# A change to a kernel

A Trainium2 kernel in raw Bass for eight cores. Each change is traced through the code before it is run; then its result is given, and at the end why.

## The inputs

From the reference program:

~~~python
kernel_name = 'mk_recurrent_d1_jaxref_2048_e7dc9e'
def setup_inputs(seed: int = 0):
    np.random.seed(seed)
    _w = jnp.asarray
    def _L0_attn_setup():
        import jax, jax.numpy as jnp
        import numpy as np
        import math
        DIM = 2048
        NUM_HEADS = 32
        HEAD_DIM = DIM // NUM_HEADS
        SEQ_LEN = 2048
        BATCH = 2
        ROPE_BASE = 10000.0
        def apply_rope(inputs, positions):
            head_dim = inputs.shape[-1]
            fraction = 2.0 * jnp.arange(head_dim // 2, dtype=inputs.dtype) / head_dim
            timescale = ROPE_BASE ** fraction
            sinusoid = positions[:, None] / timescale[None, None, :]
            sinusoid = sinusoid[..., None]
            sin = jnp.sin(sinusoid)
            cos = jnp.cos(sinusoid)
            first, second = jnp.split(inputs, 2, axis=-1)
            return jnp.concatenate([first * cos - second * sin, second * cos + first * sin], axis=-1)
        key = jax.random.key(seed)
        ks = jax.random.split(key, 9)
        s = 0.02
        inp = {'x': jax.random.normal(ks[0], (BATCH, SEQ_LEN, DIM), dtype=jnp.float32), 'wq_w': jax.random.normal(ks[1], (DIM, DIM), dtype=jnp.float32) * s, 'wq_b': jnp.zeros((DIM,), dtype=jnp.float32), 'wk_w': jax.random.normal(ks[2], (DIM, DIM), dtype=jnp.float32) * s, 'wk_b': jnp.zeros((DIM,), dtype=jnp.float32), 'wv_w': jax.random.normal(ks[3], (DIM, DIM), dtype=jnp.float32) * s, 'wv_b': jnp.zeros((DIM,), dtype=jnp.float32), 'wo_w': jax.random.normal(ks[4], (DIM, DIM), dtype=jnp.float32) * s, 'wo_b': jnp.zeros((DIM,), dtype=jnp.float32)}
        return inp
    _L0_attn_in = _L0_attn_setup()
    def _L0_ffn_setup():
        import jax, jax.numpy as jnp
        import numpy as np
        EPS = 1e-08
        def _quantize(w):
            gamma = jnp.mean(jnp.abs(w))
            return jnp.clip(jnp.round(w / (gamma + EPS)), -1.0, 1.0)
        def _bitlinear(x, w):
            return jnp.matmul(x, _quantize(w).T)
        key = jax.random.key(seed)
        k1, k2, k3, k4 = jax.random.split(key, 4)
        d, h = (2048, 5632)
        x = jax.random.normal(k1, (4, 2048, d), dtype=jnp.float32)
        w1 = jax.random.normal(k2, (h, d), dtype=jnp.float32)
        w2 = jax.random.normal(k3, (h, d), dtype=jnp.float32)
        w3 = jax.random.normal(k4, (d, h), dtype=jnp.float32)
        return {'x': x, 'w1': w1, 'w2': w2, 'w3': w3}
    _L0_ffn_in = _L0_ffn_setup()
    _d = {
        "L0_attn_x": _L0_attn_in["x"],
        "L0_attn_wq_w": _L0_attn_in["wq_w"],
        "L0_attn_wq_b": _L0_attn_in["wq_b"],
        "L0_attn_wk_w": _L0_attn_in["wk_w"],
        "L0_attn_wk_b": _L0_attn_in["wk_b"],
        "L0_attn_wv_w": _L0_attn_in["wv_w"],
        "L0_attn_wv_b": _L0_attn_in["wv_b"],
        "L0_attn_wo_w": _L0_attn_in["wo_w"],
        "L0_attn_wo_b": _L0_attn_in["wo_b"],
        "L0_ffn_w1": _L0_ffn_in["w1"],
        "L0_ffn_w2": _L0_ffn_in["w2"],
        "L0_ffn_w3": _L0_ffn_in["w3"],
    }
    _x0 = _d["L0_attn_x"]
    _d["L0_attn_x"] = jax.random.normal(jax.random.fold_in(jax.random.key(seed), 1), (8, 2048, 2048), dtype=_x0.dtype)
    del _x0
    return _d
~~~

## The kernel

This version passes the check below. Parts that the changes do not touch are left out, as marked.

~~~python
import contextlib
import math
import numpy as np
import ml_dtypes
import concourse.bass as bass
import concourse.mybir as mybir
from concourse.bass_utils import run_bass_kernel_spmd
F32 = mybir.dt.float32
BF16 = mybir.dt.bfloat16
AF = mybir.ActivationFunctionType
ALU = mybir.AluOpType
AX = mybir.AxisListType
class Cfg:
    def __init__(self, L=2048, NH=32, H=5632):
        self.L = L
        self.NH = NH
        self.HD = 64
        self.D = NH * self.HD
        self.H = H
        self.LT = L // 128
        self.DT = self.D // 128
        self.HT = H // 128
        self.OC = self.D // 512
        self.QB = L // 512
def build_nc(cfg: Cfg):
    L, D, H, NH = cfg.L, cfg.D, cfg.H, cfg.NH
    LT, DT, HT, OC, QB = cfg.LT, cfg.DT, cfg.HT, cfg.OC, cfg.QB
    NPR = NH // 2
    NSG = NPR // 4
    HH = HT // 2
    nc = bass.Bass("TRN2", target_bir_lowering=False, detect_race_conditions=False)
    es = contextlib.ExitStack()
    x_in = nc.dram_tensor("x", [L, D], F32, kind="ExternalInput")
    wqk = nc.dram_tensor("wqk", [NPR * 128, DT * 256], F32, kind="ExternalInput")
    wv = nc.dram_tensor("wv", [OC * 128, DT * 512], F32, kind="ExternalInput")
    wo = nc.dram_tensor("wo", [OC * 128, DT * 512], F32, kind="ExternalInput")
    w1 = nc.dram_tensor("w1", [H, D], F32, kind="ExternalInput")
    w2 = nc.dram_tensor("w2", [H, D], F32, kind="ExternalInput")
    w3 = nc.dram_tensor("w3", [H, D], F32, kind="ExternalInput")
    bqk_c = nc.dram_tensor("bqk", [128, 2 * NPR], F32, kind="ExternalInput")
    bv_c = nc.dram_tensor("bv", [1, D], F32, kind="ExternalInput")
    bo_c = nc.dram_tensor("bo", [1, D], F32, kind="ExternalInput")
    tab_c = nc.dram_tensor("tab_c", [NPR * 128, 2 * L], BF16, kind="ExternalInput")
    cst_c = nc.dram_tensor("cst_c", [128, 320], BF16, kind="ExternalInput")
    sel_c = nc.dram_tensor("sel_c", [128, 2], F32, kind="ExternalInput")
    out_t = nc.dram_tensor("out", [L, D], F32, kind="ExternalOutput")
    ctx_sc = nc.dram_tensor("ctx_sc", [D, L], BF16, kind="Internal")
    s_sc = nc.dram_tensor("s_sc", [L, D], BF16, kind="Internal")
    hid_sc = nc.dram_tensor("hid_sc", [LT * 128, HT * 128], BF16, kind="Internal")
    def SEM(n):
        return es.enter_context(nc.semaphore(n))
    TOP = nc.sbuf_top
    X_SZ = DT * L * 2
    V_SZ = 4 * LT * 192 * 2
    O_XNT = (TOP - (X_SZ + 2 * V_SZ + 94208)) // 64 * 64
    O_V0 = O_XNT + X_SZ
    O_V1 = O_V0 + V_SZ
    O_WQK = O_V1 + V_SZ
    O_WV = O_WQK + 16384
    O_QK = O_WV + 16384
    O_ROPE = O_QK + 16384
    O_TAB = O_ROPE + 12288
    O_EXP = O_TAB + 8192
    O_CS = O_EXP + 6144
    O_R = O_CS + 4096
    O_CTX = O_R + 2048
    O_GAM = O_CTX + 4096
    assert O_GAM + 8192 <= TOP
    nc.sbuf_top = O_XNT
    def SB(n, sh, dt):
        return es.enter_context(nc.sbuf_tensor(n, sh, dt))
    def AT(n, sh, dt, off):
        return nc.alloc_sbuf_tensor_at(n, sh, dt, offset=off)
# ... lines 74 to 76 left out
    bvb = SB("bvb", [128, 512], BF16)
# ... lines 78 to 80 left out
    nm, nx, lnx, selx, mex = small[:, 12:16], small[:, 16:18], small[:, 18:19], small[:, 20:22], small[:, 22:24]
    negm = [small[:, 24:26], small[:, 26:28]]
# ... lines 83 to 86 left out
    XNT = AT("XNT", [128, DT * L], BF16, O_XNT)
    V = [AT("V0", [128, 4 * LT * 192], BF16, O_V0), AT("V1", [128, 4 * LT * 192], BF16, O_V1)]
# ... lines 89 to 91 left out
    Wqk = [AT(f"Wqk{i}", [128, DT * 256], BF16, O_WQK + 8192 * i) for i in range(2)]
    Wv = AT("Wv", [128, DT * 512], BF16, O_WV)
    qT = [AT(f"qT{i}", [128, L], BF16, O_QK + 8192 * i) for i in range(2)]
    kT = [AT(f"kT{i}", [128, L], BF16, O_QK + 8192 * i + 4096) for i in range(2)]
    qe = [AT(f"qe{i}", [128, 1024], BF16, O_ROPE + 2048 * i) for i in range(2)]
    qs = [AT(f"qs{i}", [128, 1024], BF16, O_ROPE + 4096 + 2048 * i) for i in range(2)]
    sq = [AT(f"sq{i}", [128, 1024], BF16, O_ROPE + 8192 + 2048 * i) for i in range(2)]
    tab = AT("tab", [128, 2 * L], BF16, O_TAB)
    expb = [AT(f"expb{i}", [128, 1024], BF16, O_EXP + 2048 * i) for i in range(3)]
    cs = AT("cs", [128, 1024], F32, O_CS)
    rr = AT("rr", [128, 512], F32, O_R)
    ctxo = [AT(f"ctxo{i}", [128, 512], BF16, O_CTX + 1024 * i) for i in range(QB)]
    gch = [AT(f"gch{i}", [128, 1024], F32, O_GAM + 4096 * i) for i in range(2)]
    wos = [AT("wo0", [128, DT * 512], BF16, O_WV), AT("wo1", [128, DT * 512], BF16, O_V0)]
# ... lines 106 to 127 left out
    with contextlib.ExitStack() as ps_a:
        sc = [ps_a.enter_context(nc.psum_tensor(f"sc{i}", [128, 1024], F32)) for i in range(2)]
        psc = ps_a.enter_context(nc.psum_tensor("psc", [128, 1024], F32))
        R = [ps_a.enter_context(nc.psum_tensor(f"ring{i}", [128, 512], F32)) for i in range(2)]
    with contextlib.ExitStack() as ps_b:
        pstr = [ps_b.enter_context(nc.psum_tensor(f"pstr{i}", [128, 1024], BF16)) for i in range(4)]
    with contextlib.ExitStack() as ps_c:
        px1 = [ps_c.enter_context(nc.psum_tensor(f"px1_{i}", [128, 512], F32)) for i in range(4)]
        px2 = [ps_c.enter_context(nc.psum_tensor(f"px2_{i}", [128, 512], F32)) for i in range(4)]
    with contextlib.ExitStack() as ps_d:
        po = [ps_d.enter_context(nc.psum_tensor(f"po{i}", [128, 1024], F32)) for i in range(4)]
    d_cst, d_sel, d_bqk = SEM("d_cst"), SEM("d_sel"), SEM("d_bqk")
    d_x = [SEM(f"d_x{i}") for i in range(3)]
    d_tab = SEM("d_tab")
    d_wqk = [SEM("d_wqk0"), SEM("d_wqk1")]
    d_wv, d_bv = SEM("d_wv"), SEM("d_bv")
    d_sw = [SEM("d_swap0"), SEM("d_swap1")]
    d_g = [SEM("d_gamma0"), SEM("d_gamma1")]
    d_ctx = [SEM(f"d_ctx_st{i}") for i in range(QB)]
    d_wo = [SEM("d_wo0"), SEM("d_wo1")]
# ... lines 148 to 160 left out
    p_it = SEM("p_item")
    a_qk, v_ro, g_sq = SEM("a_qk_evicted"), SEM("v_rope"), SEM("g_square")
    v_v, v_nr, v_nx, a_ln, v_sel = SEM("v_v"), SEM("v_norm"), SEM("v_normmax"), SEM("a_lognorm"), SEM("v_sel")
    a_m, v_neg = SEM("a_bound"), SEM("v_bound")
    p_sc, a_ex, v_mk, p_av = SEM("p_scores"), SEM("a_exp"), SEM("v_masked"), SEM("p_context")
    v_cs, a_r, v_cx = SEM("v_ctx_copied"), SEM("a_reciprocal"), SEM("v_ctx")
# ... lines 167 to 172 left out
    STEPS = [(p, qb, kt) for p in range(NPR) for qb in range(QB) for kt in range(4 * qb + 4)]
    NT = len(STEPS)
    SPP = NT // NPR
    NB = NPR * QB
    MK = [0]
    for (p, qb, kt) in STEPS:
        MK.append(MK[-1] + (1 if kt >= 4 * qb else 0))
    BLK_END = {t: p * QB + qb for t, (p, qb, kt) in enumerate(STEPS) if kt == 4 * qb + 3}
    NMM = {"q": DT, "k": DT, "v": DT, "o": DT, "n": 2, "m": 1, "g": 1}
    ITEMS, BANK, PREV = [], [], []
    user = [-1, -1]
    longs = [0]
    def new_item(kind, a, b):
        if NMM[kind] == DT:
            bank = longs[0] % 2
            longs[0] += 1
        else:
            bank = longs[0] % 2
        ITEMS.append((kind, a, b))
        BANK.append(bank)
        PREV.append(user[bank])
        user[bank] = len(ITEMS) - 1
        return len(ITEMS) - 1
    STARTUP = []
    def startup_item(kind, a, b):
        STARTUP.append((kind, a, b, new_item(kind, a, b)))
# ... lines 199 to 213 left out
    startup_item("n", 0, 3)
    startup_item("m", 0, 0)
    CHUNK = [[] for _ in range(NT)]
    ENDS = [[] for _ in range(NT + 8)]
    def place(item, m, t):
        if CHUNK[t] and CHUNK[t][-1][0] == item:
            CHUNK[t][-1] = (item, CHUNK[t][-1][1], m + 1)
        else:
            CHUNK[t].append((item, m, m + 1))
        if m + 1 == NMM[ITEMS[item][0]]:
            ENDS[t].append(item)
    def fill(base, seq, inside, steps):
        tot = DT * len(seq) + sum(NMM[i[0]] for i in inside.values())
        k = 0
        for s in seq:
            item = new_item(*s)
            for m in range(DT):
                place(item, m, base + k * steps // tot)
                k += 1
                if (s, m) in inside:
                    short = new_item(*inside[(s, m)])
                    for mm in range(NMM[inside[(s, m)][0]]):
                        place(short, mm, base + k * steps // tot)
                    k += NMM[inside[(s, m)][0]]
    for p in range(NPR - 1):
        P = p + 1
# ... lines 240 to 246 left out
            fill(p * SPP, qk + [("v", g, vt + j) for j in range(4)], inside, SPP)
        else:
            fill(p * SPP, qk, inside, 27)
            for b, t in ((2, 33), (3, 34)):
                short = new_item("n", P, b)
                place(short, 0, p * SPP + t)
                place(short, 1, p * SPP + t)
# ... lines 254 to 256 left out
    O_IN = 10
# ... lines 258 to 262 left out
    NIT = len(ITEMS)
    IDX = {s: i for i, s in enumerate(ITEMS)}
    ended = [s[3] for s in STARTUP if s[0] != "t"] + [i for ends in ENDS for i in ends] + list(range(
        IDX[("o", 0, O_IN)] if O_IN < LT else IDX[("o", 1, 0)], NIT))
    FIN = {item: i + 1 for i, item in enumerate(ended)}
    assert len(ended) == NIT and len(FIN) == NIT
    QKH = {}
    ORD = {}
# ... lines 271 to 276 left out
        if kind in "qk":
            QKH[4 * a + 2 * (b // 2) + (kind == "k")] = cnt[c]
    ROPE_AT = [[] for _ in range(NT)]
    for p in range(1, NPR):
        for h, s in enumerate((("q", p, 1), ("k", p, 1), ("q", p, 3), ("k", p, 3))):
            t = next(t for t in range(NT) if IDX[s] in ENDS[t])
            ROPE_AT[t + 4].append(4 * p + h)
    SEL_AT = [-1] * NT
    for p in range(1, NPR):
        SEL_AT[(p - 1) * SPP + 37] = p
    NG1 = 2 * HT
    NG = 2 * NG1
    GSTEPS = (NPR - 1) * SPP
    def g_upto(t):
        return min(t, GSTEPS) * NG // GSTEPS
    NW = 2 * HT
    NU = HT * 4
    NP = HT * 4
    NN = 2 * LT
    NK = 2 * NN
    U3 = 4 * (HH + 1)
    def p3_upto(u):
        return max(0, u - U3) * 2 * HT // (NU - U3)
    def gamma_src(j):
        jj = j % NG1
        return (w1, w2)[j // NG1].ap()[(jj // 2) * 128:(jj // 2) * 128 + 128, (jj % 2) * 1024:(jj % 2) * 1024 + 1024]
    def w3_piece(j):
        half, ht, q = j // (2 * HT), (j // 2) % HT, j % 2
        return ht, half * 1024 + q * 512, (w3a, w3b)[half][ht][:, q * 512:(q + 1) * 512]
    def out_slice(n, t):
        return t.ap()[(n % LT) * 128:(n % LT) * 128 + 128, (n // LT) * 1024:(n // LT) * 1024 + 1024]
    def sp_program(e):
        def swap(h):
            s = h % 2
            e.wait_ge(a_qk, QKH[h])
            if h >= 2:
                e.wait_ge(v_ro, 3 * (h - 1))
            for q in range(4):
                e.dma_start(out=qs[s][q * 32:q * 32 + 32, :],
                            in_=qe[s][(q ^ 1) * 32:(q ^ 1) * 32 + 32, :]).then_inc(d_sw[s], 16)
        def tab_load(p):
            if p >= 1:
                e.wait_ge(v_ro, 12 * p)
            e.dma_start(out=tab[:, :], in_=tab_c.ap()[p * 128:(p + 1) * 128, :]).then_inc(d_tab, 16)
        def gamma_load(j):
            if j >= 2:
                e.wait_ge(v_gr, j - 1)
            e.dma_start(out=gch[j % 2][:, :], in_=gamma_src(j)).then_inc(d_g[j % 2], 16)
        def ctx_store(b):
            p, qb = b // QB, b % QB
            e.wait_ge(v_cx, 2 * (b + 1))
            e.dma_start(out=ctx_sc.ap()[p * 128:(p + 1) * 128, qb * 512:(qb + 1) * 512],
                        in_=ctxo[qb][:, :]).then_inc(d_ctx[qb], 16)
        def piece_load(i):
            for qb in range(QB):
                e.wait_ge(d_ctx[qb], 16 * (i + 1))
            e.dma_start(out=piece[i][:, :], in_=ctx_sc.ap()[i * 128:(i + 1) * 128, :]).then_inc(d_pc, 16)
        def s_store(u):
            oc, lt = u // LT, u % LT
            e.wait_ge(v_o, u + 1)
            e.dma_start(out=s_sc.ap()[lt * 128:(lt + 1) * 128, oc * 512:(oc + 1) * 512],
                        in_=stile[u % 4][:, :]).then_inc(d_st[u % 4], 16)
        def w12_load(i):
            if i >= 3:
                e.wait_ge(v_q, 2 * (i - 2))
            e.dma_start(out=stg[i % 3][:, :],
                        in_=(w1, w2)[i % 2].ap()[(i // 2) * 128:(i // 2) * 128 + 128, :]).then_inc(d_stg[i % 3], 16)
        def g3_load(j):
            if j >= 2:
                e.wait_ge(v_g3, j - 1)
            e.dma_start(out=g3[j % 2][:, :], in_=w3.ap()[j * 128:(j + 1) * 128, :]).then_inc(d_g3[j % 2], 16)
        def w3_load(j):
            ht, c0, _ = w3_piece(j)
            if j >= 2:
                e.wait_ge(v_q3, 2 * (j - 1))
            e.dma_start(out=w3s[j % 2][:, :],
                        in_=w3.ap()[ht * 128:(ht + 1) * 128, c0:c0 + 512]).then_inc(d_w3s[j % 2], 16)
        def hid_load(k):
            lt, half = (k // 2) % LT, k % 2
            e.wait_ge(d_hst[lt // 4], 16 * (HH if k == 0 else HT))
            if k < 3:
                e.wait_ge(v_q, 2 * NW)
            else:
                e.wait_ge(p_hc, k - 2)
            e.dma_start(out=hch[k % 3][:, :],
                        in_=hid_sc.ap()[lt * 128:(lt + 1) * 128,
                                        half * HH * 128:(half + 1) * HH * 128]).then_inc(d_hch[k % 3], 16)
        e.dma_start(out=cst[:, :], in_=cst_c.ap()).then_inc(d_cst, 16)
        e.dma_start(out=bqk[:, :], in_=bqk_c.ap()).then_inc(d_bqk, 16)
        e.dma_start(out=sel[:, :], in_=sel_c.ap()).then_inc(d_sel, 16)
        for lt in range(LT):
            if lt >= 3:
                e.wait_ge(v_xc, lt - 2)
            e.dma_start(out=xs[lt % 3][:, :], in_=x_in.ap()[lt * 128:(lt + 1) * 128, :]).then_inc(d_x[lt % 3], 16)
            if lt == 2:
                tab_load(0)
            if lt == 11:
                swap(0)
# ... lines 375 to 377 left out
        tab_load(1)
        gamma_load(0)
        gamma_load(1)
        for t in range(NT + 4):
            if t < NT:
                for item in ENDS[t - 2] if t >= 2 else []:
                    kind, a, b = ITEMS[item]
# ... lines 385 to 389 left out
                for j in range(g_upto(t) + 2, g_upto(t + 1) + 2):
                    if j < NG:
                        gamma_load(j)
                if t == (NPR - 2) * SPP + 36:
                    e.wait_ge(p_av, 2 * SPP * 12)
                    e.wait_ge(p_it, FIN[IDX[("n", NPR - 1, 3)]])
                    e.wait_ge(v_ro, 12 * NPR)
                    for i in range(11):
                        piece_load(i)
                if t == (NPR - 1) * SPP + 2:
                    e.wait_ge(p_av, 2 * SPP * (NPR - 1))
                    w12_load(0)
                    e.wait_ge(v_gr, NG)
                    piece_load(11)
                    piece_load(12)
                    e.wait_ge(p_sc, 2 * SPP * (NPR - 1))
                    piece_load(13)
                if t == (NPR - 1) * SPP + 4:
                    piece_load(14)
            for item in ENDS[t - 1] if t >= 1 else []:
                kind, a, b = ITEMS[item]
                if kind == "o":
                    s_store(a * LT + b)
            if t - 4 in BLK_END and STEPS[t - 4][0] < NPR - 1:
                ctx_store(BLK_END[t - 4])
        e.wait_ge(p_av, 2 * NT)
        w12_load(1)
        for u in range(O_IN, OC * LT):
            s_store(u)
        e.wait_ge(p_it, NIT)
        for i in range(4):
            e.wait_ge(d_st[i], 16 * (OC * LT // 4))
# ... lines 422 to 442 left out
    def act_program(e):
        def evict_qk(item):
            kind, p, lb = ITEMS[item]
            h = 4 * p + 2 * (lb // 2) + (kind == "k")
            c = 2 * p + (kind == "k")
            e.wait_ge(p_it, FIN[item])
            if h >= 2:
                e.wait_ge(v_ro, 3 * (h - 1))
            e.activation(qe[h % 2][:, (lb % 2) * 512:(lb % 2) * 512 + 512], R[BANK[item]][:, :], AF.Identity,
                         bias=bqk[:, c:c + 1]).then_inc(a_qk, 1)
        def log_norm(p):
            e.wait_ge(v_nx, 2 * (p + 1))
            if p >= 1:
                e.wait_ge(v_sel, p)
            e.activation(lnx[:, :], nx[:, 1:2], AF.Ln).then_inc(a_ln, 1)
        def bound(item):
            p = ITEMS[item][1]
            e.wait_ge(p_it, FIN[item])
            if p >= 1:
                e.wait_ge(v_neg, p)
            e.activation(mex[:, :], R[BANK[item]][:, 0:2], AF.Exp).then_inc(a_m, 1)
        def reciprocal(b):
            e.wait_ge(v_cs, b + 1)
            if b >= 1:
                e.wait_ge(v_cx, 2 * b)
            e.activation(rr[0:64, :], cs[64:128, 0:512], AF.Ln, scale=2.0 ** 52).then_inc(a_r, 1)
            e.activation(rr[64:128, :], cs[0:64, 512:1024], AF.Ln, scale=2.0 ** 52).then_inc(a_r, 1)
            e.wait_ge(a_r, 3 * b + 2)
            e.activation(rr[:, :], rr[:, :], AF.Exp, bias=rsc[:, :], scale=-1.0).then_inc(a_r, 1)
        e.preload_act_table_set("sqrt_and_others")
        e.wait_ge(v_ms, 3)
# ... lines 474 to 517 left out
        def hid_store(u):
            ht, lb = u // 4, u % 4
            e.wait_ge(v_hd, u + 1)
            e.dma_start(out=bass.AP(hid_sc, lb * 4 * 128 * HT * 128 + ht * 128,
                                    [[HT * 128, 128], [128 * HT * 128, 4], [1, 128]]),
                        in_=hidb[lb][:, :].rearrange("p (a c) -> p a c", a=4)).then_inc(d_hst[lb], 16)
# ... lines 524 to 533 left out
        def out_load(n):
            e.dma_start(out=xob[:, :], in_=out_slice(n, x_in)).then_inc(d_xob, 16)
            e.dma_start(out=sob[:, :], in_=out_slice(n, s_sc)).then_inc(d_sob, 16)
# ... lines 537 to 556 left out
    def pe_program(e):
        def bank_free(item):
            if PREV[item] >= 0:
                kind = ITEMS[PREV[item]][0]
                sem = {"q": a_qk, "k": a_qk, "v": v_v, "n": v_nr, "m": a_m, "g": v_th, "o": v_o}[kind]
                e.wait_ge(sem, ORD[PREV[item]])
        def run_item(item, m0, m1):
            kind, a, b = ITEMS[item]
            ps = R[BANK[item]]
            if m0 == 0:
                bank_free(item)
                if kind in "qk":
                    if kind == "q" and b == 0:
                        e.wait_ge(d_wqk[a % 2], 16 * (a // 2 + 1))
                    if a == 0:
                        e.wait_ge(a_xnt, 8 * (b + 1))
                elif kind == "v":
                    if b == 0:
                        e.wait_ge(d_wv, 16 * (a + 1))
                    if a == 0:
                        e.wait_ge(a_xnt, 2 * (b + 1))
                elif kind == "n":
                    e.wait_ge(g_sq, 4 * a + 2 * (b // 2) + 2)
                elif kind == "m":
                    e.wait_ge(v_sel, a + 1)
                elif kind == "g":
                    e.wait_ge(v_gs, 2)
                elif kind == "o":
                    if b == 0:
                        e.wait_ge(d_wo[a % 2], 16 * (a // 2 + 1))
                    if a == 0 and b == 0:
                        e.wait_ge(d_pc, 16 * (NPR - 1))
            for m in range(m0, m1):
                first, last = m == 0, m == NMM[kind] - 1
# ... lines 591 to 629 left out
        def scores(t):
            p, qb, kt = STEPS[t]
            off = max(0, kt - 4 * qb) * 128
            if t % SPP == 0:
                e.wait_ge(v_ro, 12 * (p + 1))
                if p == 0:
                    e.wait_ge(a_xnt, 2 * LT)
# ... lines 637 to 643 left out
        def context(t):
# ... lines 645 to 647 left out
            if t % (4 * SPP) == 0:
                e.wait_ge(v_v, LT * (g + 1))
                e.wait_ge(g_ms, 2)
            if kt == 0:
                e.wait_ge(v_cs, p * QB + qb)
            e.wait_ge(a_ex, 2 * (t + 1))
            if kt >= 4 * qb:
                e.wait_ge(v_mk, MK[t + 1])
            for h in range(2):
                c = pl * LT * 192 + kt * 192 + h * 64
                e.matmul(psc[:, h * 512 + off:h * 512 + 512], V[g % 2][:, c:c + 128],
                         expb[t % 3][:, h * 512:h * 512 + 512 - off],
                         start=(kt == 0), stop=(kt == 4 * qb + 3)).then_inc(p_av, 1)
        scores(0)
        scores(1)
# ... lines 663 to 670 left out
        for u in range(NU):
            ht, lb = u // 4, u % 4
            if u == 0:
                e.wait_ge(v_cs, NB)
            if u == 2:
                e.wait_ge(v_o, OC * LT)
            if u == U3 - 4:
# ... lines 678 to 724 left out
    def dve_program(e):
        def stats(lt):
            b = lt % 2
            e.wait_ge(d_x[lt % 3], 16 * (lt // 3 + 1))
            if lt >= 2:
                e.wait_ge(a_sd, lt - 1)
                e.wait_ge(v_xc, lt - 1)
            for j in range(4):
                e.bn_stats(st6[b][:, 6 * j:6 * j + 6], xs[lt % 3][:, j * 512:(j + 1) * 512]).then_inc(v_st, 1)
            e.wait_ge(v_st, 5 * lt + 4)
            e.bn_aggr(mv[b][:, :], st6[b][:, :]).then_inc(v_st, 1)
        def centre(lt):
            b = lt % 2
            e.wait_ge(a_sd, lt + 1)
            e.reciprocal(rstd[b][:, :], std[b][:, :]).then_inc(v_rs, 1)
            e.wait_ge(v_rs, lt + 1)
            if lt >= 2:
                e.wait_ge(p_tr, 2 * (lt - 1))
            e.tensor_scalar(xc[b][:, :], xs[lt % 3][:, :], mv[b][:, 0:1], rstd[b][:, 0:1],
                            ALU.subtract, ALU.mult).then_inc(v_xc, 1)
        def evict_v(item):
            g, lt = ITEMS[item][1], ITEMS[item][2]
            e.wait_ge(p_it, FIN[item])
            if lt == 0:
                e.wait_ge(d_bv, 16 * (g + 1))
                if g == 1:
                    e.wait_ge(p_tr, 2 * LT)
                elif g >= 2:
                    e.wait_ge(p_av, 2 * 4 * SPP * (g - 1))
            e.tensor_tensor(bass.AP(V[g % 2], lt * 192, [[4 * LT * 192, 128], [LT * 192, 4], [128, 2], [1, 64]]),
                            bass.AP(R[BANK[item]], 0, [[512, 128], [128, 4], [64, 2], [1, 64]]),
                            bass.AP(bvb, 0, [[512, 128], [128, 4], [64, 2], [1, 64]]), ALU.add).then_inc(v_v, 1)
        def norm(item):
            p, lb = ITEMS[item][1], ITEMS[item][2]
            e.wait_ge(p_it, FIN[item])
            if p >= 1:
                e.wait_ge(v_nx, 2 * p)
            e.tensor_reduce(nm[:, lb:lb + 1], R[BANK[item]][:, :], AX.X, ALU.max).then_inc(v_nr, 1)
            if lb == 3:
                e.wait_ge(v_nr, 4 * (p + 1))
                e.tensor_reduce(nx[:, 0:1], nm[:, :], AX.X, ALU.max).then_inc(v_nx, 1)
                e.wait_ge(v_nx, 2 * p + 1)
                if p >= 1:
                    e.wait_ge(a_ln, p)
                e.tensor_scalar_max(nx[:, 1:2], nx[:, 0:1], 1e-30).then_inc(v_nx, 1)
        def select(p):
            e.wait_ge(a_ln, p + 1)
            if p >= 1:
                e.wait_ge(p_it, FIN[IDX[("m", p - 1, 0)]])
            else:
                e.wait_ge(d_sel, 16)
            e.tensor_scalar_mul(selx[:, :], sel[:, :], lnx[:, 0:1]).then_inc(v_sel, 1)
        def bound(p):
            e.wait_ge(a_m, p + 1)
            if p >= 2:
                e.wait_ge(a_ex, 2 * SPP * (p - 1))
            e.tensor_scalar_mul(negm[p % 2][:, :], mex[:, :], -0.125).then_inc(v_neg, 1)
        def rope(h):
            p, s = h // 4, h % 2
            c0 = ((h % 4) // 2) * 1024
            dst = (qT, kT)[s][p % 2]
            e.wait_ge(d_sw[s], 64 * (h // 2 + 1))
            e.wait_ge(a_qk, QKH[h])
            if h % 4 == 0:
                e.wait_ge(d_tab, 16 * (p + 1))
                if p >= 2:
                    e.wait_ge(p_sc, 2 * SPP * (p - 1))
                elif p == 1:
                    e.wait_ge(v_xc, LT)
            e.tensor_tensor(qe[s][:, :], qe[s][:, :], tab[:, c0:c0 + 1024], ALU.mult).then_inc(v_ro, 1)
            e.tensor_tensor(qs[s][:, :], qs[s][:, :], tab[:, L + c0:L + c0 + 1024], ALU.mult).then_inc(v_ro, 1)
            e.wait_ge(v_ro, 3 * h + 2)
            if h >= 8:
                e.wait_ge(g_sq, h - 7)
            e.tensor_tensor(dst[:, c0:c0 + 1024], qe[s][:, :], qs[s][:, :], ALU.add).then_inc(v_ro, 1)
        def o_evict(item):
            oc, lt = ITEMS[item][1], ITEMS[item][2]
            u = oc * LT + lt
            e.wait_ge(p_it, FIN[item])
            if u == 0:
                e.wait_ge(d_bo, 16)
                e.wait_ge(p_av, 2 * SPP * (NPR - 2))
            if u >= 4:
                e.wait_ge(d_st[u % 4], 16 * (u // 4))
            e.tensor_tensor(stile[u % 4][:, :], R[BANK[item]][:, :], bob[:, oc * 512:(oc + 1) * 512],
                            ALU.add).then_inc(v_o, 1)
        def w12_quant(i):
            k = i % 2
            e.wait_ge(d_stg[i % 3], 16 * (i // 3 + 1))
            if i >= 4:
                e.wait_ge((p_f1, p_f2)[k], 4 * (i // 2 - 1))
            e.tensor_scalar(wb[i % 4][:, :], stg[i % 3][:, :], nthv[:, k:k + 1], 1.0,
                            ALU.is_ge, ALU.subtract).then_inc(v_q, 1)
            e.wait_ge(v_q, 2 * i + 1)
            e.scalar_tensor_tensor(wb[i % 4][:, :], stg[i % 3][:, :], thv[:, k:k + 1], wb[i % 4][:, :],
                                   ALU.is_gt, ALU.add).then_inc(v_q, 1)
        def w3_quant(j):
            dst = w3_piece(j)[2]
            if j < 2 * HT:
                e.wait_ge(d_w3s[j % 2], 16 * (j // 2 + 1))
            else:
                e.wait_ge(d_w3p[j % 2], 16 * (j // 2 - HT + 1))
            e.tensor_scalar(dst, w3s[j % 2][:, :], nthv[:, 2:3], 1.0,
                            ALU.is_ge, ALU.subtract).then_inc(v_q3, 1)
            e.wait_ge(v_q3, 2 * j + 1)
            e.scalar_tensor_tensor(dst, w3s[j % 2][:, :], thv[:, 2:3], dst,
                                   ALU.is_gt, ALU.add).then_inc(v_q3, 1)
# ... lines 832 to 834 left out
        for lt in range(LT + 1):
# ... lines 836 to 855 left out
        norm(IDX[("n", 0, 3)])
        select(0)
        bound(0)
        for t in range(NT + 5):
            if t < NT and STEPS[t][2] >= 4 * STEPS[t][1]:
                e.wait_ge(a_ex, 2 * (t + 1))
                ex = bass.AP(expb[t % 3], 0, [[1024, 128], [512, 2], [1, 128]])
                e.tensor_tensor(ex, ex, bass.AP(cst, 0, [[320, 128], [0, 2], [1, 128]]), ALU.mult).then_inc(v_mk, 1)
            for item in ENDS[t - 1] if t >= 1 else []:
                kind = ITEMS[item][0]
# ... lines 866 to 871 left out
                elif kind == "g":
                    e.wait_ge(p_it, FIN[item])
                    e.tensor_scalar(thv[:, 0:2], R[BANK[item]][:, 0:2], 0.5 / (H * D), 0.5e-8,
                                    ALU.mult, ALU.add).then_inc(v_th, 1)
                    e.wait_ge(v_th, 1)
                    e.tensor_scalar_mul(nthv[:, 0:2], thv[:, 0:2], -1.0).then_inc(v_th, 1)
            if t - 1 in BLK_END:
                b = BLK_END[t - 1]
                e.wait_ge(p_av, 2 * t)
                if b >= 1:
                    e.wait_ge(v_cx, 2 * b)
                    e.wait_ge(a_r, 3 * b)
                e.tensor_copy(cs[:, :], psc[:, :]).then_inc(v_cs, 1)
            if t < NT:
                if SEL_AT[t] >= 0:
                    select(SEL_AT[t])
                if t >= 2 and SEL_AT[t - 2] >= 0:
                    bound(SEL_AT[t - 2])
                for h in ROPE_AT[t]:
                    rope(h)
            if t - 4 in BLK_END:
                b = BLK_END[t - 4]
                qb = b % QB
                e.wait_ge(a_r, 3 * (b + 1))
                if b >= QB:
                    e.wait_ge(d_ctx[qb], 16 * (b // QB))
                e.tensor_tensor(ctxo[qb][0:64, :], cs[0:64, 0:512], rr[0:64, :], ALU.mult).then_inc(v_cx, 1)
                e.tensor_tensor(ctxo[qb][64:128, :], cs[64:128, 512:1024], rr[64:128, :],
                                ALU.mult).then_inc(v_cx, 1)
            for j in range(g_upto(t), g_upto(t + 1)):
                e.wait_ge(d_g[j % 2], 16 * (j // 2 + 1))
                e.tensor_reduce(gacc[:, j:j + 1], gch[j % 2][:, :], AX.X, ALU.add,
# ... lines 904 to 909 left out
        for u in range(O_IN, OC * LT):
            o_evict(IDX[("o", u // LT, u % LT)])
            if u == 24:
                e.wait_ge(p_sc, 2 * NT)
                w12_quant(0)
            if u == 40:
                w12_quant(1)
        e.wait_ge(p_it, NIT)
        for u in range(NU):
            ht, lb = u // 4, u % 4
# ... lines 920 to 946 left out
        for n in range(NN):
# ... lines 948 to 950 left out
            for c in range(1 if n < NN - 1 else 2):
                cc = slice(0, 1024) if n < NN - 1 else slice(c * 512, (c + 1) * 512)
                e.wait_ge(a_g, n + c + 1)
                e.wait_ge(d_sob, 16 * (n + 1))
                e.tensor_tensor(po[n % 4][:, cc], po[n % 4][:, cc], sob[:, cc], ALU.mult).then_inc(v_sg, 1)
                e.wait_ge(d_xob, 16 * (n + 1))
                e.wait_ge(v_sg, n + c + 1)
                e.tensor_tensor(xob[:, cc], po[n % 4][:, cc], xob[:, cc], ALU.add).then_inc(v_ou, 1)
    def pool_program(e):
        def wqk_load(p):
            if p >= 2:
                e.wait_ge(p_it, FIN[IDX[("k", p - 2, 3)]])
            e.dma_start(out=Wqk[p % 2][:, :], in_=wqk.ap()[p * 128:(p + 1) * 128, :]).then_inc(d_wqk[p % 2], 16)
        def wv_load(g):
            if g >= 1:
                e.wait_ge(p_it, FIN[IDX[("v", g - 1, LT - 1)]])
                e.wait_ge(v_v, LT * g)
            e.dma_start(out=Wv[:, :], in_=wv.ap()[g * 128:(g + 1) * 128, :]).then_inc(d_wv, 16)
            e.dma_start(out=bvb[:, :], in_=bass.AP(bv_c, g * 512, [[0, 128], [1, 512]])).then_inc(d_bv, 16)
        def square(h):
            p, s = h // 4, h % 2
            c0 = ((h % 4) // 2) * 1024
            src = (qT, kT)[s][p % 2][:, c0:c0 + 1024]
            e.wait_ge(v_ro, 3 * (h + 1))
            if h >= 2:
                e.wait_ge(p_it, FIN[IDX[("n", p, 1) if h % 4 >= 2 else ("n", p - 1, 3)]])
            e.tensor_tensor(sq[s][:, :], src, src, ALU.mult).then_inc(g_sq, 1)
        def wo_load(oc):
            e.dma_start(out=wos[oc % 2][:, :], in_=wo.ap()[oc * 128:(oc + 1) * 128, :]).then_inc(d_wo[oc % 2], 16)
        wqk_load(0)
        wv_load(0)
        e.memset(bass.AP(V[0], 64, [[4 * LT * 192, 128], [192, 4 * LT], [1, 64]]), 1.0).then_inc(g_ms, 1)
        square(0)
        square(1)
        wqk_load(1)
        square(2)
        square(3)
        e.wait_ge(p_tr, 2 * LT)
        e.memset(bass.AP(V[1], 64, [[4 * LT * 192, 128], [192, 4 * LT], [1, 64]]), 1.0).then_inc(g_ms, 1)
        for t in range(NT):
            p, i = t // SPP, t % SPP
            if i == 1 and p % 4 == 0 and p // 4 + 1 < NSG:
                wv_load(p // 4 + 1)
            for h in ROPE_AT[t]:
                square(h)
            if i == 34 and p + 3 < NPR:
                wqk_load(p + 3)
            if i == 34 and p == 0:
                wqk_load(2)
            if t == 12 * SPP + 4:
                e.wait_ge(p_av, 2 * 12 * SPP)
                e.wait_ge(p_it, FIN[IDX[("v", NSG - 1, LT - 1)]])
                wo_load(0)
                wo_load(1)
            if t == 13 * SPP + 4:
                e.wait_ge(p_av, 2 * 13 * SPP)
                e.dma_start(out=bob[:, :], in_=bass.AP(bo_c, 0, [[0, 128], [1, D]])).then_inc(d_bo, 16)
        for oc in range(2, OC):
            e.wait_ge(p_it, FIN[IDX[("o", oc - 2, LT - 1)]])
            wo_load(oc)
        e.wait_ge(v_hd, NU)
        for b in range(4):
            e.wait_ge(d_hst[b], 16 * HT)
        for j in range(2 * HT, NP):
            ht, c0, _ = w3_piece(j)
            e.wait_ge(v_q3, 2 * (j - 1))
            e.dma_start(out=w3s[j % 2][:, :],
                        in_=w3.ap()[ht * 128:(ht + 1) * 128, c0:c0 + 512]).then_inc(d_w3p[j % 2], 16)
    with nc.allow_low_precision(reason="bf16 transposes and bf16 staging by design"), \
         nc.Block() as block:
        @block.sync
        def _(e):
            sp_program(e)
        @block.scalar
        def _(e):
            act_program(e)
        @block.tensor
        def _(e):
            pe_program(e)
        @block.vector
        def _(e):
            dve_program(e)
        @block.gpsimd
        def _(e):
            pool_program(e)
    return nc
def make_consts(cfg: Cfg):
    L, NH = cfg.L, cfg.NH
# ... lines 1039 to 1052 left out
def column_blocks(cfg, w, n):
    w = np.asarray(w, np.float32)
    w = w.reshape(w.shape[0] // n, n, cfg.DT, 128)
    return w.transpose(0, 3, 2, 1)
def make_in_maps(cfg, x_all, wq_, bq_, wk_, bk_, wv_, bv_, wo_, bo_, w1_, w2_, w3_, n_cores):
    tab, cst, sel = make_consts(cfg)
    def flat(a):
        return np.ascontiguousarray(a, np.float32).reshape(a.shape[0] * 128, -1)
# ... lines 1061 to 1080 left out
def kernel(L0_attn_x, L0_attn_wq_w, L0_attn_wq_b, L0_attn_wk_w, L0_attn_wk_b,
           L0_attn_wv_w, L0_attn_wv_b, L0_attn_wo_w, L0_attn_wo_b,
           L0_ffn_w1, L0_ffn_w2, L0_ffn_w3):
    cfg = Cfg()
    nc = build_nc(cfg)
    in_maps = make_in_maps(cfg, L0_attn_x, L0_attn_wq_w, L0_attn_wq_b,
                           L0_attn_wk_w, L0_attn_wk_b, L0_attn_wv_w, L0_attn_wv_b,
                           L0_attn_wo_w, L0_attn_wo_b, L0_ffn_w1, L0_ffn_w2,
                           L0_ffn_w3, 8)
    res = run_bass_kernel_spmd(nc, in_maps, core_ids=list(range(8)))
    return np.stack([np.asarray(res.results[b]["out"], np.float32) for b in range(8)])
~~~

## The check

Each version is built for the chip and then run in the instruction-level simulator with its race detector on. The run must end, and the outputs must be finite and agree with the reference within bounds. A version can fail by a data race, a semaphore race, a deadlock, NaN or inf, wrong values, a read of memory that it has not written, or a refusal by the build. The simulator fills memory that was never written with NaN and refuses most reads of bytes that still belong to an earlier tile.

## Change 1, to the kernel above

~~~diff
--- before.py
+++ after.py
@@ -214,7 +214,7 @@
     startup_item("n", 0, 3)
     startup_item("m", 0, 0)
     CHUNK = [[] for _ in range(NT)]
-    ENDS = [[] for _ in range(NT + 8)]
+    ENDS = [[] for _ in range(NT + 9)]
     def place(item, m, t):
         if CHUNK[t] and CHUNK[t][-1][0] == item:
             CHUNK[t][-1] = (item, CHUNK[t][-1][1], m + 1)
@@ -247,7 +247,7 @@
             fill(p * SPP, qk + [("v", g, vt + j) for j in range(4)], inside, SPP)
         else:
             fill(p * SPP, qk, inside, 27)
-            for b, t in ((2, 33), (3, 34)):
+            for b, t in ((2, 32), (3, 33)):
                 short = new_item("n", P, b)
                 place(short, 0, p * SPP + t)
                 place(short, 1, p * SPP + t)
@@ -277,16 +277,18 @@
         if kind in "qk":
             QKH[4 * a + 2 * (b // 2) + (kind == "k")] = cnt[c]
     ROPE_AT = [[] for _ in range(NT)]
+    SQ_AT = [[] for _ in range(NT)]
     for p in range(1, NPR):
         for h, s in enumerate((("q", p, 1), ("k", p, 1), ("q", p, 3), ("k", p, 3))):
             t = next(t for t in range(NT) if IDX[s] in ENDS[t])
-            ROPE_AT[t + 4].append(4 * p + h)
+            ROPE_AT[t + 6].append(4 * p + h)
+            SQ_AT[t + 2].append(4 * p + h)
     SEL_AT = [-1] * NT
     for p in range(1, NPR):
         SEL_AT[(p - 1) * SPP + 37] = p
     NG1 = 2 * HT
     NG = 2 * NG1
-    GSTEPS = (NPR - 1) * SPP
+    GSTEPS = (NPR - 2) * SPP + 20
     def g_upto(t):
         return min(t, GSTEPS) * NG // GSTEPS
     NW = 2 * HT
@@ -368,7 +370,7 @@
             if lt >= 3:
                 e.wait_ge(v_xc, lt - 2)
             e.dma_start(out=xs[lt % 3][:, :], in_=x_in.ap()[lt * 128:(lt + 1) * 128, :]).then_inc(d_x[lt % 3], 16)
-            if lt == 2:
+            if lt == 8:
                 tab_load(0)
             if lt == 11:
                 swap(0)
@@ -378,7 +380,7 @@
         tab_load(1)
         gamma_load(0)
         gamma_load(1)
-        for t in range(NT + 4):
+        for t in range(NT + 6):
             if t < NT:
                 for item in ENDS[t - 2] if t >= 2 else []:
                     kind, a, b = ITEMS[item]
@@ -390,28 +392,37 @@
                 for j in range(g_upto(t) + 2, g_upto(t + 1) + 2):
                     if j < NG:
                         gamma_load(j)
-                if t == (NPR - 2) * SPP + 36:
+                if t == (NPR - 2) * SPP + 2:
                     e.wait_ge(p_av, 2 * SPP * 12)
-                    e.wait_ge(p_it, FIN[IDX[("n", NPR - 1, 3)]])
-                    e.wait_ge(v_ro, 12 * NPR)
-                    for i in range(11):
+                    e.wait_ge(p_it, FIN[IDX[("k", NPR - 2, 3)]])
+                    for i in range(4):
                         piece_load(i)
-                if t == (NPR - 1) * SPP + 2:
-                    e.wait_ge(p_av, 2 * SPP * (NPR - 1))
-                    w12_load(0)
+                if t == (NPR - 2) * SPP + 24:
                     e.wait_ge(v_gr, NG)
                     piece_load(11)
                     piece_load(12)
+                if t == (NPR - 2) * SPP + 31:
+                    e.wait_ge(p_it, FIN[IDX[("k", NPR - 1, 3)]])
+                    piece_load(4)
+                    piece_load(5)
+                if t == (NPR - 2) * SPP + 36:
+                    e.wait_ge(v_ro, 12 * NPR)
+                    e.wait_ge(p_it, FIN[IDX[("n", NPR - 1, 3)]])
+                    for i in range(6, 11):
+                        piece_load(i)
+                if t == (NPR - 1) * SPP + 2:
                     e.wait_ge(p_sc, 2 * SPP * (NPR - 1))
                     piece_load(13)
-                if t == (NPR - 1) * SPP + 4:
+                    e.wait_ge(p_av, 2 * SPP * (NPR - 1))
+                    w12_load(0)
+                if t == (NPR - 1) * SPP + 5:
                     piece_load(14)
             for item in ENDS[t - 1] if t >= 1 else []:
                 kind, a, b = ITEMS[item]
                 if kind == "o":
                     s_store(a * LT + b)
-            if t - 4 in BLK_END and STEPS[t - 4][0] < NPR - 1:
-                ctx_store(BLK_END[t - 4])
+            if t - 5 in BLK_END and STEPS[t - 5][0] < NPR - 1:
+                ctx_store(BLK_END[t - 5])
         e.wait_ge(p_av, 2 * NT)
         w12_load(1)
         for u in range(O_IN, OC * LT):
@@ -462,7 +473,7 @@
                 e.wait_ge(v_neg, p)
             e.activation(mex[:, :], R[BANK[item]][:, 0:2], AF.Exp).then_inc(a_m, 1)
         def reciprocal(b):
-            e.wait_ge(v_cs, b + 1)
+            e.wait_ge(v_cs, 2 * (b + 1))
             if b >= 1:
                 e.wait_ge(v_cx, 2 * b)
             e.activation(rr[0:64, :], cs[64:128, 0:512], AF.Ln, scale=2.0 ** 52).then_inc(a_r, 1)
@@ -567,12 +578,12 @@
                 bank_free(item)
                 if kind in "qk":
                     if kind == "q" and b == 0:
-                        e.wait_ge(d_wqk[a % 2], 16 * (a // 2 + 1))
+                        e.wait_ge(d_wqk[a % 2], 64 * (a // 2 + 1))
                     if a == 0:
                         e.wait_ge(a_xnt, 8 * (b + 1))
                 elif kind == "v":
                     if b == 0:
-                        e.wait_ge(d_wv, 16 * (a + 1))
+                        e.wait_ge(d_wv, 64 * (a + 1))
                     if a == 0:
                         e.wait_ge(a_xnt, 2 * (b + 1))
                 elif kind == "n":
@@ -583,7 +594,7 @@
                     e.wait_ge(v_gs, 2)
                 elif kind == "o":
                     if b == 0:
-                        e.wait_ge(d_wo[a % 2], 16 * (a // 2 + 1))
+                        e.wait_ge(d_wo[a % 2], 64 * (a // 2 + 1))
                     if a == 0 and b == 0:
                         e.wait_ge(d_pc, 16 * (NPR - 1))
             for m in range(m0, m1):
@@ -648,12 +659,12 @@
             if t % (4 * SPP) == 0:
                 e.wait_ge(v_v, LT * (g + 1))
                 e.wait_ge(g_ms, 2)
-            if kt == 0:
-                e.wait_ge(v_cs, p * QB + qb)
             e.wait_ge(a_ex, 2 * (t + 1))
             if kt >= 4 * qb:
                 e.wait_ge(v_mk, MK[t + 1])
             for h in range(2):
+                if kt == 0 and p + qb > 0:
+                    e.wait_ge(v_cs, 2 * (p * QB + qb) - 1 + h)
                 c = pl * LT * 192 + kt * 192 + h * 64
                 e.matmul(psc[:, h * 512 + off:h * 512 + 512], V[g % 2][:, c:c + 128],
                          expb[t % 3][:, h * 512:h * 512 + 512 - off],
@@ -671,7 +682,7 @@
         for u in range(NU):
             ht, lb = u // 4, u % 4
             if u == 0:
-                e.wait_ge(v_cs, NB)
+                e.wait_ge(v_cs, 2 * NB)
             if u == 2:
                 e.wait_ge(v_o, OC * LT)
             if u == U3 - 4:
@@ -778,7 +789,7 @@
             e.wait_ge(a_m, p + 1)
             if p >= 2:
                 e.wait_ge(a_ex, 2 * SPP * (p - 1))
-            e.tensor_scalar_mul(negm[p % 2][:, :], mex[:, :], -0.125).then_inc(v_neg, 1)
+            e.tensor_scalar_mul(negm[p % 2][:, :], mex[:, :], -0.125 * (1 + 2.0 ** -6)).then_inc(v_neg, 1)
         def rope(h):
             p, s = h // 4, h % 2
             c0 = ((h % 4) // 2) * 1024
@@ -791,12 +802,18 @@
                     e.wait_ge(p_sc, 2 * SPP * (p - 1))
                 elif p == 1:
                     e.wait_ge(v_xc, LT)
+            e.wait_ge(g_sq, h + 1)
             e.tensor_tensor(qe[s][:, :], qe[s][:, :], tab[:, c0:c0 + 1024], ALU.mult).then_inc(v_ro, 1)
             e.tensor_tensor(qs[s][:, :], qs[s][:, :], tab[:, L + c0:L + c0 + 1024], ALU.mult).then_inc(v_ro, 1)
             e.wait_ge(v_ro, 3 * h + 2)
-            if h >= 8:
-                e.wait_ge(g_sq, h - 7)
             e.tensor_tensor(dst[:, c0:c0 + 1024], qe[s][:, :], qs[s][:, :], ALU.add).then_inc(v_ro, 1)
+        def scale(b):
+            qb = b % QB
+            e.wait_ge(a_r, 3 * (b + 1))
+            if b >= QB:
+                e.wait_ge(d_ctx[qb], 16 * (b // QB))
+            e.tensor_tensor(ctxo[qb][0:64, :], cs[0:64, 0:512], rr[0:64, :], ALU.mult).then_inc(v_cx, 1)
+            e.tensor_tensor(ctxo[qb][64:128, :], cs[64:128, 512:1024], rr[64:128, :], ALU.mult).then_inc(v_cx, 1)
         def o_evict(item):
             oc, lt = ITEMS[item][1], ITEMS[item][2]
             u = oc * LT + lt
@@ -856,7 +873,7 @@
         norm(IDX[("n", 0, 3)])
         select(0)
         bound(0)
-        for t in range(NT + 5):
+        for t in range(NT + 6):
             if t < NT and STEPS[t][2] >= 4 * STEPS[t][1]:
                 e.wait_ge(a_ex, 2 * (t + 1))
                 ex = bass.AP(expb[t % 3], 0, [[1024, 128], [512, 2], [1, 128]])
@@ -875,13 +892,16 @@
                                     ALU.mult, ALU.add).then_inc(v_th, 1)
                     e.wait_ge(v_th, 1)
                     e.tensor_scalar_mul(nthv[:, 0:2], thv[:, 0:2], -1.0).then_inc(v_th, 1)
+            if t - 5 in BLK_END:
+                scale(BLK_END[t - 5])
             if t - 1 in BLK_END:
                 b = BLK_END[t - 1]
-                e.wait_ge(p_av, 2 * t)
                 if b >= 1:
                     e.wait_ge(v_cx, 2 * b)
                     e.wait_ge(a_r, 3 * b)
-                e.tensor_copy(cs[:, :], psc[:, :]).then_inc(v_cs, 1)
+                for h in range(2):
+                    e.wait_ge(p_av, 2 * (t - 1) + h + 1)
+                    e.tensor_copy(cs[:, h * 512:(h + 1) * 512], psc[:, h * 512:(h + 1) * 512]).then_inc(v_cs, 1)
             if t < NT:
                 if SEL_AT[t] >= 0:
                     select(SEL_AT[t])
@@ -889,15 +909,6 @@
                     bound(SEL_AT[t - 2])
                 for h in ROPE_AT[t]:
                     rope(h)
-            if t - 4 in BLK_END:
-                b = BLK_END[t - 4]
-                qb = b % QB
-                e.wait_ge(a_r, 3 * (b + 1))
-                if b >= QB:
-                    e.wait_ge(d_ctx[qb], 16 * (b // QB))
-                e.tensor_tensor(ctxo[qb][0:64, :], cs[0:64, 0:512], rr[0:64, :], ALU.mult).then_inc(v_cx, 1)
-                e.tensor_tensor(ctxo[qb][64:128, :], cs[64:128, 512:1024], rr[64:128, :],
-                                ALU.mult).then_inc(v_cx, 1)
             for j in range(g_upto(t), g_upto(t + 1)):
                 e.wait_ge(d_g[j % 2], 16 * (j // 2 + 1))
                 e.tensor_reduce(gacc[:, j:j + 1], gch[j % 2][:, :], AX.X, ALU.add,
@@ -957,57 +968,65 @@
                 e.wait_ge(v_sg, n + c + 1)
                 e.tensor_tensor(xob[:, cc], po[n % 4][:, cc], xob[:, cc], ALU.add).then_inc(v_ou, 1)
     def pool_program(e):
-        def wqk_load(p):
-            if p >= 2:
+        def wqk_load(p, j):
+            if p >= 2 and j == 0:
                 e.wait_ge(p_it, FIN[IDX[("k", p - 2, 3)]])
-            e.dma_start(out=Wqk[p % 2][:, :], in_=wqk.ap()[p * 128:(p + 1) * 128, :]).then_inc(d_wqk[p % 2], 16)
-        def wv_load(g):
-            if g >= 1:
+            e.dma_start(out=Wqk[p % 2][:, j * 1024:(j + 1) * 1024],
+                        in_=wqk.ap()[p * 128:(p + 1) * 128, j * 1024:(j + 1) * 1024]).then_inc(d_wqk[p % 2], 16)
+        def wv_load(g, j):
+            if g >= 1 and j == 0:
                 e.wait_ge(p_it, FIN[IDX[("v", g - 1, LT - 1)]])
                 e.wait_ge(v_v, LT * g)
-            e.dma_start(out=Wv[:, :], in_=wv.ap()[g * 128:(g + 1) * 128, :]).then_inc(d_wv, 16)
-            e.dma_start(out=bvb[:, :], in_=bass.AP(bv_c, g * 512, [[0, 128], [1, 512]])).then_inc(d_bv, 16)
+            e.dma_start(out=Wv[:, j * 2048:(j + 1) * 2048],
+                        in_=wv.ap()[g * 128:(g + 1) * 128, j * 2048:(j + 1) * 2048]).then_inc(d_wv, 16)
+            if j == 3:
+                e.dma_start(out=bvb[:, :], in_=bass.AP(bv_c, g * 512, [[0, 128], [1, 512]])).then_inc(d_bv, 16)
         def square(h):
             p, s = h // 4, h % 2
-            c0 = ((h % 4) // 2) * 1024
-            src = (qT, kT)[s][p % 2][:, c0:c0 + 1024]
-            e.wait_ge(v_ro, 3 * (h + 1))
+            e.wait_ge(a_qk, QKH[h])
             if h >= 2:
                 e.wait_ge(p_it, FIN[IDX[("n", p, 1) if h % 4 >= 2 else ("n", p - 1, 3)]])
-            e.tensor_tensor(sq[s][:, :], src, src, ALU.mult).then_inc(g_sq, 1)
-        def wo_load(oc):
-            e.dma_start(out=wos[oc % 2][:, :], in_=wo.ap()[oc * 128:(oc + 1) * 128, :]).then_inc(d_wo[oc % 2], 16)
-        wqk_load(0)
-        wv_load(0)
+            e.tensor_tensor(sq[s][:, :], qe[s][:, :], qe[s][:, :], ALU.mult).then_inc(g_sq, 1)
+        def wo_load(oc, j):
+            e.dma_start(out=wos[oc % 2][:, j * 2048:(j + 1) * 2048],
+                        in_=wo.ap()[oc * 128:(oc + 1) * 128, j * 2048:(j + 1) * 2048]).then_inc(d_wo[oc % 2], 16)
         e.memset(bass.AP(V[0], 64, [[4 * LT * 192, 128], [192, 4 * LT], [1, 64]]), 1.0).then_inc(g_ms, 1)
+        e.wait_ge(d_x[0], 16)
+        for j in range(4):
+            wqk_load(0, j)
+        e.wait_ge(d_x[2], 16)
+        for j in range(4):
+            wv_load(0, j)
         square(0)
         square(1)
-        wqk_load(1)
+        for j in range(4):
+            wqk_load(1, j)
         square(2)
         square(3)
         e.wait_ge(p_tr, 2 * LT)
         e.memset(bass.AP(V[1], 64, [[4 * LT * 192, 128], [192, 4 * LT], [1, 64]]), 1.0).then_inc(g_ms, 1)
         for t in range(NT):
             p, i = t // SPP, t % SPP
-            if i == 1 and p % 4 == 0 and p // 4 + 1 < NSG:
-                wv_load(p // 4 + 1)
-            for h in ROPE_AT[t]:
+            if i in (1, 4, 7, 10) and p % 4 == 0 and p // 4 + 1 < NSG:
+                wv_load(p // 4 + 1, i // 3)
+            if i in (12, 14, 16, 18) and p == 0:
+                wqk_load(2, i // 2 - 6)
+            for h in SQ_AT[t]:
                 square(h)
-            if i == 34 and p + 3 < NPR:
-                wqk_load(p + 3)
-            if i == 34 and p == 0:
-                wqk_load(2)
-            if t == 12 * SPP + 4:
+            if i in (28, 31, 34, 37) and p + 3 < NPR:
+                wqk_load(p + 3, (i - 28) // 3)
+            if t == 12 * SPP + 2:
                 e.wait_ge(p_av, 2 * 12 * SPP)
                 e.wait_ge(p_it, FIN[IDX[("v", NSG - 1, LT - 1)]])
-                wo_load(0)
-                wo_load(1)
+            if p == 12 and i in (2, 7, 12, 17, 22, 27, 32, 37):
+                wo_load(i // 20, (i // 5) % 4)
             if t == 13 * SPP + 4:
                 e.wait_ge(p_av, 2 * 13 * SPP)
                 e.dma_start(out=bob[:, :], in_=bass.AP(bo_c, 0, [[0, 128], [1, D]])).then_inc(d_bo, 16)
         for oc in range(2, OC):
             e.wait_ge(p_it, FIN[IDX[("o", oc - 2, LT - 1)]])
-            wo_load(oc)
+            for j in range(4):
+                wo_load(oc, j)
         e.wait_ge(v_hd, NU)
         for b in range(4):
             e.wait_ge(d_hst[b], 16 * HT)
~~~

### Trace

1. Diff by hunk, numbers only. `ENDS` grows by one. Short items `n(P,2)`, `n(P,3)` move to steps 32 and 33 for late pairs. Ropes sit at end+6 and squares at end+2 (`SQ_AT`). `GSTEPS` becomes 580. `tab_load(0)` moves to lt 8. SP's loop gains two trips, piece loads are regrouped, and the context store is at t-5. `v_cs` now counts two per block. `d_wqk`, `d_wv` and `d_wo` count 64 per load. `negm` grows by 1/64. `square` reads `qe` instead of `qT`/`kT`. `scale` runs at t-5. The copy of `psc` to `cs` is split by bank. Pool loads are cut in quarters and spread out.

2. Sizes: SPP = 4+8+12+16 = 40, NPR = 16, NT = 640, QB = 4. DVE reaches t = 645 and reads `ENDS[644]`, inside 649. The last block end is 639 and its scale is at 644, inside the loop. The late fill for P=15 starts at 560 and ends by 586, so its last rope is at about 592 and its last square at about 588. Both lists have 640 entries.

3. Does anything overwrite `qe[s]` while Pool squares it? `square(h)` waits `a_qk, QKH[h]`, so both halves are evicted. `rope(h)` overwrites `qe` only after `e.wait_ge(g_sq, h + 1)`, and squares run in h order. The next eviction into that buffer waits `v_ro, 3 * (h - 1)`, hence rope(h-2), hence square(h-2). The swap DMA's read is covered by `d_sw`, 64 per swap. Reader and writer are ordered.

4. The removed wait `g_sq, h - 7` protected `dst` from the old square. Squares no longer touch `qT`/`kT`. The remaining readers are the scores, held by `p_sc, 2 * SPP * (p - 1)` at h%4==0, which precedes the other three ropes in the queue. Nothing lost.

5. Is `sq[s]` overwritten too soon? The readers are the `n` matmuls. h%4>=2 waits for `n(p,1)` and h%4<2 for `n(p-1,3)`, as before. The producer edge `g_sq, 4 * a + 2 * (b // 2) + 2` remains. For late pairs k3 ends near 26, its square is at 28, and `n(P,2)` is at 32.

6. Can the new wait in `rope` lock? In steady state Pool's step T-4 lies before DVE's step T. Pool waits for `n(p,1)`, whose bank needs an earlier norm on DVE. The positions of the early `n` items and DVE's startup order are in omitted lines. At startup rope(2) needs square(2), hence `n(0,1)`, hence possibly norm(0,0). If DVE issued rope(2) before norm(0,0), this would close a cycle; the printed lines do not show that order. It remains a risk, not a finding.

7. Numerics of the square: rotation keeps each head's norm, since it mixes only the 32-row halves within a head. The difference between rounded `qe` and rounded roped values is bf16-sized, and the bound gains 1.6 percent. The bound is only a softmax shift; context and row sum share it. The value stays right.

8. Split copy. Block b ends at step e, and DVE is at t = e+1. Half h waits `p_av, 2 * (t - 1) + h + 1`: for e = 3, 7 then 8. The matmuls of step 3 are increments 7 and 8. `psc` halves are 512 fp32 columns, one 2 KiB bank each, so DVE on bank 0 beside PE on bank 1 does not collide under the Trainium skill's PSUM page.

9. Reuse of `psc`: block n's first matmul h waits `2 * n - 1 + h`: for n = 1, 1 and 2; for n = 63, 125 and 126. The half-0 copy of block n-1 is increment 2n-1. The condition `p + qb > 0` excludes only block 0. The reciprocal waits `2 * (b + 1)` and phase 2 waits `2 * NB` = 128. Counts agree.

10. `cs` reuse with scale later: a block of four steps ends at e and its predecessor at e-4, so the predecessor's scale also falls at t = e+1. It stands before the copy in the loop, so `v_cx, 2 * b` can be met. Had it stood after, DVE would wait on itself. ACT's reciprocal position is omitted, but its printed waits come from the copy four steps earlier. `ctx_store` moves to t-5 with it.

11. Piece 14: block 59 ends at 599, scale is at DVE 604, the store at SP 604, the load at SP 605. DVE 604 has no mask wait, since step 604 is qb 1, kt 0. The placement of `o(0,0)` is omitted; one ending at 603 or earlier would block. The p=15 qb 0 scale moves to DVE 608 behind evictions of `ENDS[607]`; that too depends on the omitted placement.

12. Early pieces. Piece addresses are omitted. Waits match freed space in size: 0-3 need 16 KiB, against the 8 KiB V0 tail (`p_av` 960) plus Wqk0 (`k(14,3)`). Pieces 4-5 match Wqk1 (`k(15,3)`), 6-10 match 12288+8192 bytes of rope and tab (`v_ro` 192, `n(15,3)`), and 11-12 match `gch` (`v_gr` NG). This is consistent, though not proven.

13. Does SP block itself? At 584 it waits for all gamma reduces, which DVE finishes in step 579; all those loads are issued by then. At 591 it waits for `k(15,3)`, ending near 586, with its swaps issued at end+2. At 596, rope(63) at 592 and `n(15,3)` at 593 are behind it. At 602 `p_sc` and `p_av` 1200 refer to step 599. No cycle in these.

14. Quarter loads. Wqk: columns j*1024 of 4096; i = 28, 31, 34, 37 give 0-3, and i = 12, 14, 16, 18 give `i // 2 - 6` = 0-3. Wv: i = 1, 4, 7, 10 give 0-3 of 2048 columns. Wo: i = 2..37 give (0,0)..(0,3), (1,0)..(1,3). Only j = 0 waits, but later quarters follow on the same issuing queue.

15. DMA counts: the skill's DMA page warns that partial completions can fill a count. Each wait takes the full 64 times the number of loads, and the next load on the semaphore starts only after items that had waited for the previous one, so a partial sum cannot stand in. Casting F32 to BF16 stays on gpsimd, as required. `bvb` is written after the j = 0 wait on `v_v`.

16. Startup on Pool: `d_x[0]` 16 and `d_x[2]` 16 come from loads 0 and 2. Load 3 waits `v_xc` 1, which follows load 0; load 5 follows `v_xc` 3, hence load 2. These early x loads do not need Pool. `tab_load(0)` at lt 8 still precedes swap(0), and rope waits `d_tab`.

17. Weighing: no printed line gives a fault. The riskiest new access is rope's in-place write of `qe` beside Pool's square, closed by `e.wait_ge(g_sq, h + 1)`. The residual risk is a deadlock through the omitted startup order or the placement of `o` items, then an omitted piece address. The forecast is a pass.

Verdict before the run: it passes the check (chance of passing: 80 in 100).

### Result

The version passed the check. It also gave the right result on a Trainium2 chip.

## Why change 1 passed

A near version deadlocked:

~~~text
DeadlockException: Deadlock detected!
simulate(): machine quiescent with 5 timeline(s) still parked — deadlock:
  Core 0: SP waits for an instruction of its own.
  Core 0: SP is stuck at I-1206 (EventSemaphore, just before kernel.py:335): d_ctx_st3 (Sem118) is 224 and must be >= 240. SP I-1209 (DMACopy, kernel.py:330) would add 16, but comes 3 instructions after this wait, on the same engine.
  Core 0: PL is stuck at I-31538 (EventSemaphore, just before kernel.py:991): p_item (Sem154) is 273 and must be >= 289. PE I-15890 (Matmult, kernel.py:623) would add 1, but comes 38 instructions after I-15852, where PE is stuck; 63 more instructions would add to it.
[cut]
~~~

From that version to this one:

~~~diff
--- before.py
+++ after.py
@@ -416,5 +416,5 @@
                     e.wait_ge(p_av, 2 * SPP * (NPR - 1))
                     w12_load(0)
-                if t == (NPR - 1) * SPP + 4:
+                if t == (NPR - 1) * SPP + 5:
                     piece_load(14)
             for item in ENDS[t - 1] if t >= 1 else []:
~~~

The tightest spot is the hand-over of context block 59 (p = 14, qb = 3). It ends at step 599. `if t - 5 in BLK_END and STEPS[t - 5][0] < NPR - 1` issues its store at the end of SP trip 604. `piece_load(14)` waits for `d_ctx[3]` to reach 16 * 15 = 240, so it must be issued later. `if t == (NPR - 1) * SPP + 5` puts it at trip 605.

The near version had `+ 4`. In trip 604 the load's wait then preceded the store in SP's own program. The message shows this: `d_ctx_st3` is 224 (14 stores), needs 240, and the DMA that adds 16 comes 3 instructions after the wait, on the same engine. The rule comes from code and message: an engine cannot pass its own wait to reach the increment that meets it. Before the change `+ 4` was safe, because the store stood at t - 4, in trip 603.

The other stuck engines follow. Pool needs `p_item` 289 and sees 273, exactly 16 items short. That fits `wo_load(2)` waiting for `("o", 0, LT - 1)` while PE is likely held before `("o", 0, 0)` by `e.wait_ge(d_pc, 16 * (NPR - 1))`; PE's wait is not printed.

DVE's `scale` at t - 5 stands before the copy into `cs`, so its `v_cx` wait is met too.

The trace in hindsight. Step 11 decided it: "the store at SP 604, the load at SP 605". Recounted, 599 + 5 = 604 and 600 + 5 = 605, the one-trip gap that the near version lost. Step 13's check of SP against itself covered waits at trips 584, 591, 596 and 602, though not the `d_ctx` waits inside the piece loads nor those of pieces 0 to 3 at trip 562, and step 10 the same hazard on DVE.



Steps 6, 11 and 12 left doubts on omitted lines: the startup order of `rope` and `norm`, the placement of the `o` items, and the piece addresses. The passing run shows no deadlock or race from them in the simulator; the separate chip run gave the right result. Those lines themselves remain unseen.

To carry over. When a producer's issue is moved to a later trip of a hand-scheduled loop, recount the trip and the place within the trip of every wait on its semaphore in the same engine's program, above all for the last block, whose consumer may follow by a single trip.
